# A change to a kernel

A Trainium2 kernel in raw Bass. Each change is traced through the code before it is run; then its result is given, and at the end why.

## The inputs

The reference program's inputs, by name, type and shape:

~~~text
x: float32 [6250, 256]
src: int32 [100000]
dst: int32 [100000]
L0_gnn_W1: float32 [256, 512]
L0_gnn_b1: float32 [512]
L0_gnn_W2: float32 [512, 256]
L0_gnn_b2: float32 [256]
L0_ffn_Wr: float32 [256, 8]
L0_ffn_br: float32 [8]
L0_ffn_W1: float32 [8, 256, 256]
L0_ffn_b1: float32 [8, 256]
L0_ffn_g1: float32 [8, 256]
L0_ffn_be1: float32 [8, 256]
L0_ffn_m1: float32 [8, 256]
L0_ffn_v1: float32 [8, 256]
L0_ffn_W2: float32 [8, 256, 256]
L0_ffn_b2: float32 [8, 256]
L0_ffn_g2: float32 [8, 256]
L0_ffn_be2: float32 [8, 256]
L0_ffn_m2: float32 [8, 256]
L0_ffn_v2: float32 [8, 256]
L0_ffn_Wo: float32 [8, 256, 256]
L0_ffn_bo: float32 [8, 256]
~~~

## The kernel

This version passes the check below. Parts that the changes do not touch are left out, as marked.

~~~python
from contextlib import ExitStack
import concourse.bass as bass
from concourse import mybir
F32 = mybir.dt.float32
F16 = mybir.dt.float16
I32 = mybir.dt.int32
ALU = mybir.AluOpType
ACT = mybir.ActivationFunctionType
AX = mybir.AxisListType
ENG = mybir.EngineType
P = 128
N = 6250
D = 256
KD = D // P
# ... lines 15 to 17 left out
EX = 8
BINS = -(-N // P)
LAST = N - (BINS - 1) * P
NPAD = BINS * P
EP, EF = 125, 800
SW = 1024
NBLK = SW // P
# ... lines 25 to 31 stand in the diff
NPAIR = NENT // 2
HE = NENT // 2
EPC = 10
CHUNKS = NENT // EPC
RW = 12
assert FIRST[G] == BINS and NENT % 2 == 0 and NENT == EPC * CHUNKS
SLOTS = 18
RING = SLOTS // 2
TK_SLOT = (SLOTS * D - NENT) // D
RE = (NENT - SLOTS) // 2
# ... lines 42 to 45 left out
def entry_plan():
    done = PRO_PAIRS
    plan = []
    for g in range(G):
        for e in range(EX):
# ... lines 51 to 53 left out
            places = [[] for _ in range(5)]
# ... lines 55 to 60 left out
    plan = [[[next(order) for _ in place] for place in step] for step in plan]
    assert done == NPAIR and len(flat) == NPAIR - PRO_PAIRS
    return plan
def halves_of(x):
    return 2 if GS[x // EX] > 2 else 1
# ... lines 66 to 78 left out
PADKEY = KEYBASE | (MASK << BITS) | MASK
EPS_LN = 1e-5
EPS_BN = 1e-3
WS = 64.0
# ... lines 83 to 89 stand in the diff
        def ps(name, shape, dt=F32):
            return ctx.enter_context(nc.psum_tensor(name, shape, dt))
        def sem(name):
            return ctx.enter_context(nc.semaphore(name))
        acc = sb("acc", [P, BINS, D], F32)
        accf = acc[:].rearrange("p b d -> p (b d)")
        wsp = [sb(f"wsplit{l}", [P, EX, KD, 2, D], F16) for l in range(3)]
        wrs = sb("wrs", [P, KD, 2, EX], F16)
        gbuf = sb("gbuf", [P, SLOTS, 2 * D], F16)
        onehot = sb("onehot", [P, SLOTS, P], F16)
        dsti = sb("dsti", [P, NENT], I32)
        khalf = sb("khalf", [P, SW // 2], F32)
        idle = sb("idle", [P, 2], F32)
        srel = sb("srel", [P, NENT], F32)
        bofs = sb("bofs", [1, CHUNKS, RW], I32)
# ... lines 105 to 110 stand in the diff
        bns = sb("bns", [P, 2, 2 * EX], F32)
        bnt = sb("bnt", [P, 2, 2 * EX], F32)
        ident = sb("ident", [P, P], F32)
        iota_row = sb("iota_row", [P, P], F16)
        xt = sb("xt", [P, 2, GT, D], F32)
        hs = sb("hs", [P, GT, D], F32)
        hT = sb("hT", [P, KD, GT * P], F32)
        yT = sb("yT", [P, 2, 2, KD, GT * P], F16)
        zz = sb("zz", [P, 2, 2, GT * P], F32)
        h1 = sb("h1", [P, 2, 2, KD, GT * P], F16)
        h2 = sb("h2", [P, 2, 2, KD, GT * P], F16)
        stat = sb("stat", [P, GT, 6], F32)
        mv = sb("mv", [P, GT, 2], F32)
        sd = sb("sd", [P, GT], F32)
        rstd = sb("rstd", [P, GT], F32)
        nmr = sb("nmr", [P, GT], F32)
        lg = sb("lg", [P, GT, EX], F32)
        mx = sb("mx", [P, GT], F32)
        nmx = sb("nmx", [P, GT], F32)
        ew = sb("ew", [P, GT, EX], F32)
        es = sb("es", [P, GT], F32)
        er = sb("er", [P, GT], F32)
        wn = sb("wn", [P, GT, EX], F32)
        w64 = sb("w64", [P, 2, GT, EX], F32)
        wh = sb("wh", [P, GT, EX], F16)
# ... lines 136 to 142 stand in the diff
        sums = sb("sums", [P, BINS], F32)
        nmean = sb("nmean", [P, BINS], F32)
        sqs = sb("sqs", [P, BINS], F32)
        xsd = sb("xsd", [P, BINS], F32)
        xrs = sb("xrs", [P, BINS], F32)
        xnm = sb("xnm", [P, BINS], F32)
# ... lines 149 to 157 left out
        bcol = sb("bcol", [P, 1], F32)
# ... lines 159 to 169 left out
        wst = h2[:].rearrange("p q a k n -> p (q a k n)").bitcast(F32).rearrange(
            "p (s k n) -> p s k n", s=4, k=KD)
        nst = onehot[:].rearrange("p e n -> p (e n)")[:, 0:4 * 2 * D].rearrange("p (s d) -> p s d", s=4)
# ... lines 173 to 177 left out
        cbi = nst[:, 0, 0:2 * (BINS + 1)].bitcast(I32)
        cbf = nst[:, 1, 0:2 * (BINS + 1)].bitcast(F32)
        gb32 = gbuf[:].rearrange("p s d -> p (s d)").bitcast(F32)
        iotk = gb32[:, 0:NENT]
        tk = gb32[:, SLOTS * D - NENT:SLOTS * D]
        Mm = gb32[:, 2 * NENT:3 * NENT]
        bk = hT[:].rearrange("p k n -> p (k n)")[:, 0:NENT]
# ... lines 185 to 191 left out
        xt32 = xt[:].rearrange("p a t d -> p (a t d)")
        gw1 = xt32[:, 0:KD * HID].rearrange("p (k n) -> p k n", k=KD)
        gw2 = xt32[:, 1024:1024 + KH * D].rearrange("p (k n) -> p k n", k=KH)
        w1T = hT[:].rearrange("p k n -> p (k n)").rearrange("p (c n) -> p c n", c=KH)
        b1b = yt32[:, 1024:1024 + KH * P].rearrange("p (c n) -> p c n", c=KH)
        PA = ps("PA", [P, 2, 512])
        PB = ps("PB", [P, 2, 512])
        PT = ps("PT", [P, 2, 512])
        PN = ps("PN", [P, 2, D])
        PL = ps("PL", [P, 2, D])
        SHARED = (PN, PL)
# ... lines 203 to 211 stand in the diff
            "bo_done", "bo_added", "l1_done", "l2_done", "l3_done", "z1_ready", "z2_ready", "lo1_ready", "lo2_ready",
            "y3_added", "out0", "out1", "ord_ready", "mem0")}
        wst_in = [sem(f"wst_in{i}") for i in range(4)]
        gat = [sem(f"gathered{i}") for i in range(SLOTS)]
# ... lines 216 to 222 left out
        def loads_upto(g):
            return 16 * sum(GS[i] for i in range(g % 2, g + 1, 2))
# ... lines 225 to 232 left out
        NW = 3 * EX + 1
        def piece(n):
            if n == 3 * EX:
                return Wr.rearrange("(k p) e -> p k e", p=P), EX, wrs[:, :, 0, :], wrs[:, :, 1, :]
            l, e = n // EX, n % EX
            w = (W1, W2, Wo)[l]
            return w[e].rearrange("(k p) n -> p k n", p=P), D, wsp[l][:, e, :, 0, :], wsp[l][:, e, :, 1, :]
        @block.sync
        def _(sp):
            sp.dma_start(edges[0:EP, 0, :], src.rearrange("(p n) -> p n", p=EP)).then_inc(s["edges_in"], 16)
            sp.dma_start(edges[0:EP, 1, :], dst.rearrange("(p n) -> p n", p=EP)).then_inc(s["edges_in"], 16)
            sp.wait_ge(s["mem0"], 1)
            for c in range(4):
# ... lines 246 to 251 stand in the diff
                sp.dma_start(prm[:, j, :], a.rearrange("e (k p) -> (e k) p", p=P)).then_inc(s["small_in"], 16)
            for i in range(3):
                sp.dma_start(bosb[i * EX:(i + 1) * EX, :], bo).then_inc(s["small_in"], 16)
            sp.dma_start(br1[:], br.rearrange("(a n) -> a n", a=1)).then_inc(s["small_in"], 16)
            sp.dma_start(b2r[:], gb2.rearrange("(a n) -> a n", a=1)).then_inc(s["small_in"], 16)
            with nc.allow_non_contiguous_dma(reason="512 biases, once"):
                sp.dma_start(b1c[:], gb1.rearrange("(c p) -> p c", p=P)).then_inc(s["small_in"], 16)
            def load_weights(pieces):
                for n in pieces:
                    w, width, _, _ = piece(n)
                    if n >= 4:
                        sp.wait_ge(s["whi_ready"], n - 3)
# ... lines 264 to 282 stand in the diff
                _, b = nc.values_load_multi_w_load_instructions(
# ... lines 284 to 290 stand in the diff
                    skip_runtime_bounds_check_because=IN_RANGE)
                sp.wait_ge(s["y3_added"], all_thirds(EX * g + EX - 1))
                for i in range(GS[g]):
                    sp.dma_start(out[bass.ds(b[i] * P, P), :], xt[:, g % 2, i, :]).then_inc(s[f"out{g % 2}"], 16)
            load_x(0)
            load_x(1)
            for g in range(G):
                store(g)
                if g + 2 < G:
                    sp.wait_ge(s[f"out{g % 2}"], loads_upto(g))
                    load_x(g + 2)
            for g in (G - 2, G - 1):
                sp.wait_ge(s[f"out{g % 2}"], loads_upto(g))
        @block.gpsimd
        def _(pool):
# ... lines 306 to 309 left out
            pool.memset(acc[:, BINS - 1, :], 0.0).then_inc(s["mem0"], 1)
# ... lines 311 to 325 left out
            step(pool.tensor_copy(bcol[:], pidx[:]))
# ... lines 327 to 329 left out
            step(pool.tensor_copy(iotk, tk))
            step(pool.tensor_scalar(cntb[:], cbf, -1.0, 0.5, ALU.mult, ALU.add))
            split = [0]
            def bias(ins):
# ... lines 334 to 340 stand in the diff
            bias(pool.tensor_copy(high, bosb[:]))
            bias(pool.tensor_tensor(low, bosb[:], high, ALU.subtract))
# ... lines 343 to 348 stand in the diff
                for n in pieces:
                    _, width, hi, lo = piece(n)
# ... lines 351 to 372 stand in the diff
            for k in range(NENT):
                if k == TK_SLOT or k == SLOTS:
                    pool.wait_ge(s["ord_ready"], 1)
                if k >= SLOTS and k % 2 == 0:
                    pool.wait_ge(s["ent_done"], k // 2 - RING + 1)
                pool.indirect_dma_start(gbuf[:, k % SLOTS, :], None, xn_dram,
                                        bass.IndirectOffsetOnAxis(dsti[:, k:k + 1], 0)).then_inc(gat[k % SLOTS], 16)
        @block.scalar
        def _(act):
# ... lines 382 to 389 left out
            for l in range(2):
                nc.scalar.activation(prw[:, l, 0, :], prm[:, 5 * l + 4, :], ACT.Sqrt,
                                     bias=epsbn[0:2 * EX, :]).then_inc(s["bn_sqrt"], 1)
            act.wait_ge(s["x_in"], 16 * 5)
            jk = junk[:, 0:D]
            for t in range(BINS):
# ... lines 396 to 399 left out
                nc.scalar.activation(jk, acc[:, t, :], ACT.Copy, accum_out=sums[:, t:t + 1]).then_inc(s["x_summed"], 1)
            def weights_high(pieces):
                for n in pieces:
                    _, width, hi, _ = piece(n)
                    act.wait_ge(wst_in[n % 4], 16 * (n // 4 + 1))
                    part = wst[:, n % 4, :, 0:width]
                    nc.scalar.activation(hi, part, ACT.Copy, scale=WS)
                    nc.scalar.activation(part, part, ACT.Copy, scale=WS).then_inc(s["whi_ready"], 1)
            weights_high(range(W_FIRST))
            def prep(ins):
                ins.then_inc(s["prep_act"], 1)
            for c in range(KH):
                prep(nc.scalar.activation(b1b[:, c, :], ones[:], ACT.Copy, scale=b1c[:, c:c + 1]))
            act.wait_ge(s["prep_pe"], 1)
            prep(nc.scalar.activation(w1T.rearrange("p c n -> p (c n)"), PT[:].rearrange("p a n -> p (a n)"), ACT.Copy))
            act.wait_ge(s["prep_pe"], 2)
# ... lines 416 to 421 stand in the diff
                prep(nc.scalar.activation(bnt[:, l, :], PT[:, 0, 32 * l + 16:32 * l + 32], ACT.Copy))
            act.wait_ge(s["nmean_ready"], 1)
            for t in range(BINS):
                if t:
                    act.wait_ge(s["x_squared"], t)
                else:
                    act.wait_ge(s["x_summed"], BINS)
                nc.scalar.activation(jk, acc[:, t, :], ACT.Square, bias=nmean[:, t:t + 1],
# ... lines 430 to 438 stand in the diff
                    act.wait_ge(s[f"nst_stored{t % 4}"], 16 * (t // 4))
# ... lines 440 to 445 stand in the diff
                    ordi[0:1, FIRST[g]:FIRST[g + 1]], engines=[ENG.Activation], min_val=0, max_val=BINS - 1,
                    skip_runtime_bounds_check_because=IN_RANGE)
                if g:
                    act.wait_ge(s["yT_done"], g)
                for i in range(GS[g]):
                    nc.scalar.activation(hs[:, i, :], accf[:, bass.ds(b[i] * D, D)], ACT.Copy).then_inc(s["hs_ready"], 1)
            def rows_T(g):
                w = GS[g] * P
                act.wait_ge(s["hT_done"], g + 1)
                if g:
                    act.wait_ge(s["lin_done"], g)
                for k in range(KD):
                    nc.scalar.activation(hT[:, k, 0:w], PT[:, k, 0:w], ACT.Copy).then_inc(s["hT_sb"], 1)
            def deviation(g):
                act.wait_ge(s["var_ready"], g + 1)
                nc.scalar.activation(sd[:, 0:GS[g]], mv[:, 0:GS[g], 1], ACT.Sqrt, bias=epsln[:]).then_inc(s["sd_ready"], 1)
            def normalise(g):
                act.wait_ge(s["nmr_ready"], g + 1)
                act.wait_ge(s["hT_done"], g + 1)
                for i in range(GS[g]):
                    nc.scalar.activation(hs[:, i, :], xt[:, g % 2, i, :], ACT.Identity, bias=nmr[:, i:i + 1],
                                         scale=rstd[:, i:i + 1]).then_inc(s["y_ready"], 1)
            def y_high(g):
                w = GS[g] * P
                act.wait_ge(s["yT_done"], g + 1)
                for k in range(KD):
                    nc.scalar.activation(yT[:, g % 2, 0, k, 0:w], PT[:, k, 0:w], ACT.Copy).then_inc(s["yhi_ready"], 1)
            def exps(g):
                act.wait_ge(s["max_ready"], g + 1)
                for i in range(GS[g]):
                    nc.scalar.activation(ew[:, i, :], lg[:, i, :], ACT.Exp, bias=nmx[:, i:i + 1],
                                         accum_out=es[:, i:i + 1]).then_inc(s["ex_ready"], 1)
            def weights_T(g):
                act.wait_ge(s["wT_done"], g + 1)
                nc.scalar.activation(wT[:, 0:GS[g] * P], PT[0:3 * EX, 0, 0:GS[g] * P], ACT.Copy).then_inc(s["wT_sb"], 1)
            def z1(x):
                e, w = x % EX, GS[x // EX] * P
                for h in range(2):
# ... lines 484 to 487 left out
                    nc.scalar.activation(h1[:, e % 2, 0, h, 0:w], PA[:, h, 0:w], ACT.Relu, bias=sh, scale=sc)
                    nc.scalar.activation(PA[:, h, 0:w], PA[:, h, 0:w], ACT.Relu, bias=sh,
                                         scale=sc).then_inc(s["z1_ready"], 1)
            def z2(x):
                e, w = x % EX, GS[x // EX] * P
                for h in range(2):
                    act.wait_ge(s["l2_done"], 2 * x + h + 1)
                    if x >= 2:
                        act.wait_ge(s["l3_done"], all_thirds(x - 2))
                    sc, sh = bns[:, 1, 2 * e + h:2 * e + h + 1], bnt[:, 1, 2 * e + h:2 * e + h + 1]
                    nc.scalar.activation(h2[:, e % 2, 0, h, 0:w], PB[:, h, 0:w], ACT.Relu, bias=sh, scale=sc)
                    nc.scalar.activation(PB[:, h, 0:w], PB[:, h, 0:w], ACT.Relu, bias=sh,
# ... lines 500 to 511 stand in the diff
                g, e = divmod(x, EX)
                after = g + 1 < G
                if x + 1 < EX * G:
                    z1(x + 1)
                if after:
                    if e == 5:
                        deviation(g + 1)
                    if e == 4:
                        rows_T(g + 1)
# ... lines 521 to 525 left out
                if after and e == 7:
                    exps(g + 1)
                if after and e == 3:
                    rows(g + 1)
                if after and e == 5:
                    normalise(g + 1)
        @block.vector
        def _(dve):
# ... lines 534 to 548 left out
            def batch_norm():
                np_ = [0]
                def own(ins, wait=True):
                    np_[0] += 1
                    ins.then_inc(s["prep_own"], 1)
                    if wait:
                        dve.wait_ge(s["prep_own"], np_[0])
                dve.wait_ge(s["bn_sqrt"], 2)
# ... lines 557 to 563 left out
                for l in range(2):
                    V.tensor_tensor(prw[:, l, 3, :], prw[:, l, 3, :], prm[:, 5 * l + 2, :], ALU.add).then_inc(s["prep_dve"], 1)
# ... lines 566 to 584 left out
            def schedule():
                nS = [0]
                def st(ins, wait=True):
                    nS[0] += 1
                    ins.then_inc(s["sched_dve"], 1)
                    if wait:
                        dve.wait_ge(s["sched_dve"], nS[0])
                dve.wait_ge(s["sched_pe"], 1)
# ... lines 593 to 606 left out
                dve.wait_ge(s["sched_pe"], 2)
                st(V.tensor_scalar(Lm[:], PL[0:BINS, 0, 0:BINS], sm[:, 5:6], None, ALU.is_gt))
                yield
                dve.wait_ge(s["sched_pe"], 3)
# ... lines 611 to 621 left out
                dve.wait_ge(s["sched_pe"], 4)
# ... lines 623 to 626 left out
                dve.wait_ge(s["sched_dve"], nS[0])
# ... lines 628 to 631 left out
                dve.wait_ge(s["sched_pe"], 5)
                st(V.tensor_copy(ordi[0:1, 0:BINS], PN[0:1, 0, 0:BINS]))
                for blk in range(NBLK):
                    V.tensor_scalar(PmA[:, blk * SLOTS:(blk + 1) * SLOTS], tk[:, 0:SLOTS], pcol[:, blk:blk + 1], None,
                                    ALU.is_equal).then_inc(s["firsts"], 1)
# ... lines 637 to 640 left out
            def partition_signs():
# ... lines 642 to 651 left out
                V.tensor_scalar(sgn[:], gray[:, 2:10], -2.0, 1.0, ALU.mult, ALU.add).then_inc(s["diag"], 1)
                dve.wait_ge(s["diag"], 11)
                for j in range(7):
                    V.tensor_scalar(dsg[:, j, :], ident[:], sgn[:, 1 + j:2 + j], None, ALU.mult).then_inc(s["diag"], 1)
# ... lines 656 to 665 left out
            for level in range(1, 11):
                m = 1 << level
                width = -(-EF // m) * m
                if level == 6:
                    partition_signs()
                if level == 10:
                    V.tensor_scalar(keyf[1 - cur[0]], keyf[cur[0]], sgn[:, 0:1], None, ALU.mult).then_inc(s["sorted_step"], 1)
# ... lines 673 to 683 left out
            pieces = schedule()
            for j in range(1, 8):
                for hf in range(2):
# ... lines 687 to 691 left out
                    low = khalf[:, hf * 256:hf * 256 + 256].rearrange("p (b m) -> p b m", m=h)
                    V.tensor_copy(low, a[:, :, 0:h]).then_inc(s["sorted_step"], 1)
# ... lines 694 to 705 left out
                if j == 4:
                    dve.wait_ge(s["xsd_ready"], 1)
                    V.reciprocal(xrs[:], xsd[:]).then_inc(s["xrs_ready"], 1)
# ... lines 709 to 735 left out
            dve.wait_ge(s["sched_pe"], 6)
            V.tensor_copy(pat[:, 0:SLOTS], PL[:, 1, 0:SLOTS]).then_inc(s["firsts"], 1)
            dve.wait_ge(s["firsts"], NBLK + 1)
            V.tensor_scalar(dsti[:, 0:SLOTS], pati[:, 0:SLOTS], MASK, None, ALU.bitwise_and).then_inc(s["firsts"], 1)
            dve.wait_ge(s["firsts"], NBLK + 2)
            V.tensor_scalar(dsti[:, 0:SLOTS], dsti[:, 0:SLOTS], N - 1, None, ALU.min).then_inc(s["first_ready"], 1)
            first_columns = slice(0, SLOTS)
            V.tensor_scalar(srcs[:, first_columns].bitcast(I32), pati[:, first_columns], BITS, MASK,
                            ALU.logical_shift_right, ALU.bitwise_and).then_inc(s["firsts"], 1)
            dve.wait_ge(s["firsts"], NBLK + 3)
            V.tensor_copy(srcs[:, first_columns], srcs[:, first_columns].bitcast(I32)).then_inc(s["firsts"], 1)
            dve.wait_ge(s["firsts"], NBLK + 4)
            V.scalar_tensor_tensor(out=srel[:, first_columns], in0=bk[:, first_columns], scalar=-float(P),
                                   in1=srcs[:, first_columns], op0=ALU.mult, op1=ALU.add).then_inc(s["firsts"], 1)
            for i in range(4):
                dve.wait_ge(s[f"nst_stored{i}"], 16 * ((BINS - 1 - i) // 4 + 1))
            for blk in range(2, NBLK):
                dve.wait_ge(s["sched_pe"], 6 + blk - 1)
                V.tensor_scalar(Pm[blk % 2], tk[:, SLOTS:], pcol[:, blk:blk + 1], None,
                                ALU.is_equal).then_inc(s["select"], 1)
                if blk == 3:
                    dve.wait_ge(s["firsts"], NBLK + 5)
# ... lines 758 to 760 left out
            dve.wait_ge(s["sched_pe"], 6 + NBLK)
            for i in range(2):
                V.tensor_copy(pat[:, SLOTS + i * RE:SLOTS + (i + 1) * RE], PT[:, i, 0:RE]).then_inc(s["select"], 1)
# ... lines 764 to 767 left out
            def other_rows():
# ... lines 769 to 773 left out
                V.scalar_tensor_tensor(out=srel[:, SLOTS:], in0=bk[:, SLOTS:], scalar=-float(P), in1=srcs[:, SLOTS:],
                                       op0=ALU.mult, op1=ALU.add).then_inc(s["select"], 1)
# ... lines 776 to 782 left out
            def add_pair(p, mask=True):
# ... lines 784 to 786 left out
                for i in range(2):
# ... lines 788 to 793 left out
                    V.tensor_tensor(to, to, bank(("E", p))[:, i, :], ALU.add).then_inc(s["acc_done"], 1)
# ... lines 795 to 801 left out
            def linear_add(g):
                T, par = GS[g], g % 2
                dve.wait_ge(s[f"xt_in{par}"], loads_upto(g))
                dve.wait_ge(s["lin_done"], g + 1)
                for i in range(T):
                    own(V.tensor_tensor(xt[:, par, i, :], xt[:, par, i, :], PT[:, i // 2, (i % 2) * D:(i % 2) * D + D],
                                        ALU.add), i == T - 1)
            def statistics(g, part):
                T, par = GS[g], g % 2
                for i in range(*{0: (0, T // 2), 1: (T // 2, 3 * T // 4), 2: (3 * T // 4, T)}[part]):
                    own(V.bn_stats(stat[:, i, :], xt[:, par, i, :]), i == T - 1)
                if part < 2:
                    return
                own(V.memset(idle[:, 0:1], 0.0), False)
                for i in range(T):
                    ins = V.bn_aggr(mv[:, i, :], stat[:, i, :])
                    if i == T - 1:
                        ins.then_inc(s["var_ready"], 1)
            def shift(g):
# ... lines 821 to 823 left out
                V.scalar_tensor_tensor(out=nmr[:, 0:T], in0=mv[:, 0:T, 0], scalar=-1.0, in1=rstd[:, 0:T],
                                       op0=ALU.mult, op1=ALU.mult).then_inc(s["nmr_ready"], 1)
            def y_low(g, k):
                w = GS[g] * P
                dve.wait_ge(s["yhi_ready"], g * KD + k + 1)
                V.tensor_tensor(yT[:, g % 2, 1, k, 0:w], PT[:, k, 0:w], yT[:, g % 2, 0, k, 0:w],
                                ALU.subtract).then_inc(s["ylo_ready"], 1)
            def maxima(g):
# ... lines 832 to 837 left out
                V.tensor_scalar(nmx[:, 0:T], mx[:, 0:T], -1.0, None, ALU.mult).then_inc(s["max_ready"], 1)
# ... lines 839 to 844 left out
            def router_parts(g):
# ... lines 846 to 851 left out
                V.tensor_tensor(w3[:, 0:T, EX:2 * EX], wn[:, 0:T, :], wh[:, 0:T, :], ALU.subtract).then_inc(s["w_ready"], 1)
# ... lines 853 to 862 left out
            def lo1(x, h):
                e, w = x % EX, GS[x // EX] * P
                dve.wait_ge(s["z1_ready"], 2 * x + h + 1)
                V.tensor_tensor(h1[:, e % 2, 1, h, 0:w], PA[:, h, 0:w], h1[:, e % 2, 0, h, 0:w],
                                ALU.subtract).then_inc(s["lo1_ready"], 1)
            def lo2(x, h):
                e, w = x % EX, GS[x // EX] * P
                dve.wait_ge(s["z2_ready"], 2 * x + h + 1)
                V.tensor_tensor(h2[:, e % 2, 1, h, 0:w], PB[:, h, 0:w], h2[:, e % 2, 0, h, 0:w],
                                ALU.subtract).then_inc(s["lo2_ready"], 1)
            def weigh(x, half):
                g, e = divmod(x, EX)
                T, par = GS[g], g % 2
# ... lines 876 to 882 left out
                else:
                    dve.wait_ge(s["y3_added"], third[x - 1, half])
                for i in range(2 * half, min(2 * half + 2, T)):
                    ins = V.scalar_tensor_tensor(out=xt[:, par, i, :], in0=bank(("L", x, half))[:, i % 2, :],
# ... lines 887 to 893 stand in the diff
                    for q in range(4):
                        onehots(RING + q)
                if p == PRO_AT["linear"]:
                    linear_add(0)
                    for part in range(3):
                        statistics(0, part)
# ... lines 900 to 907 left out
            for x in range(EX * G):
                g, e = divmod(x, EX)
                after = g + 1 < G
# ... lines 911 to 914 left out
                if after and e == 5:
                    statistics(g + 1, 1)
# ... lines 917 to 922 left out
                if after and e == 5:
                    statistics(g + 1, 2)
                if after and e == 6:
                    y_low(g + 1, 0)
                if after and e == 7:
# ... lines 928 to 932 left out
                lo2(x, 0)
                if e == 2 and halves_of(x) == 2:
                    biases(g, 1)
                if after and e == 5:
# ... lines 937 to 957 stand in the diff
        def _(pe):
            T_ = nc.tensor
            pa, pb = [x_[:].rearrange("p a n -> p (a n)") for x_ in (PA, PB)]
            def prep():
                pe.wait_ge(s["gnnw_in"], 32)
                pe.wait_ge(s["consts"], 18)
                for k in range(KD):
                    for c in range(KH):
                        last = T_.transpose(PT[:, c // 2, (c % 2) * D + k * P:(c % 2) * D + k * P + P],
                                            gw1[:, k, c * P:(c + 1) * P], ident[:])
                last.then_inc(s["prep_pe"], 1)
                pe.wait_ge(s["prep_act"], KH + 1)
                for m in range(KD):
                    for c in range(KH):
                        T_.matmul(PN[:, m, :], w1T[:, c, m * P:(m + 1) * P], gw2[:, c, :], start=c == 0, stop=c == KH - 1)
                pe.wait_ge(s["small_in"], 16 * 16)
                for c in range(KH):
                    T_.matmul(PL[:, 0, :], b1b[:, c, :], gw2[:, c, :], start=c == 0, stop=False)
                T_.matmul(PL[:, 0, :], ones[0:1, :], b2r[:], start=False, stop=True)
                T_.matmul(PL[:, 1, 0:EX], ones[0:1, :], br1[:], start=True, stop=True).then_inc(s["prep_pe"], 1)
                pe.wait_ge(s["prep_dve"], 2)
                for l in range(2):
                    for q in range(2):
                        last = T_.transpose(PT[:, 0, (2 * l + q) * 16:(2 * l + q) * 16 + 16], prw[:, l, 2 + q, :],
                                            ident[0:2 * EX, 0:2 * EX])
                last.then_inc(s["prep_pe"], 1)
# ... lines 984 to 997 left out
            for j in range(1, 8):
                warm(pa)
                for hf in range(2):
                    pe.wait_ge(s["sorted_step"], at(next(turn)))
                    for b in range(4 * hf, 4 * hf + 4):
                        last = T_.matmul(pa[:, b * P:(b + 1) * P], keyf[cur][:, b * P:(b + 1) * P], dsg[:, j - 1, :],
                                         start=True, stop=True)
                    last.then_inc(s["turned"], 1)
                if j == 5:
                    pe.wait_ge(s["sched_dve"], SCHED_B)
                    T_.matmul(PL[0:BINS, 0, 0:BINS], mb[:], ident[0:BINS, 0:BINS], start=True,
                              stop=True).then_inc(s["sched_pe"], 1)
                if j == 6:
                    pe.wait_ge(s["prep_act"], KH + 7)
                    pe.wait_ge(s["sched_dve"], SCHED_M)
                    for i in range(2):
                        T_.matmul(PT[:, i, 0:HE], bbc[:], Mm[0:BINS, i * HE:(i + 1) * HE], start=True, stop=True)
                        last = T_.matmul((PN, PL)[i][:].rearrange("p a d -> p (a d)")[:, 0:HE], dbc[:],
                                         Mm[0:BINS, i * HE:(i + 1) * HE], start=True, stop=True)
                    last.then_inc(s["sched_pe"], 1)
                if j == 7:
                    pe.wait_ge(s["sched_dve"], SCHED_T)
                    T_.matmul(PN[:, 0, 0:BINS], bbc[:], Rm[:], start=True, stop=True).then_inc(s["sched_pe"], 1)
                cur = (cur + j) % 2
                warm(pb)
                for hf in range(2):
                    pe.wait_ge(s["sorted_step"], at(next(turn)))
                    for b in range(4 * hf, 4 * hf + 4):
                        last = T_.transpose(pb[:, b * P:(b + 1) * P], keyf[cur][:, b * P:(b + 1) * P], ident[:])
                    last.then_inc(s["turned"], 1)
                if j == 2:
                    prep()
                if j == 4:
                    pe.wait_ge(s["b12_ready"], 1)
                    pe.wait_ge(s["counted"], BINS + 1)
                    T_.matmul(PL[0:BINS, 0, 0:1], cnt[:, 0:BINS], ones[:, 0:1], start=True, stop=True)
                    T_.matmul(PL[0:BINS, 0, 1:2], cnt[:, 1:BINS + 1], ones[:, 0:1], start=True,
                              stop=True).then_inc(s["sched_pe"], 1)
                if j == 5:
                    pe.wait_ge(s["sched_dve"], SCHED_B + 1)
                    T_.matmul(PL[0:BINS, 1, 0:2], Lm[:], sm[:, 3:5], start=True, stop=True).then_inc(s["sched_pe"], 1)
            pe.wait_ge(s["firsts"], NBLK)
            warm(pb)
            pe.wait_ge(s["sorted_step"], next(turn))
            for blk in range(NBLK):
                last = T_.matmul(PL[:, 1, 0:SLOTS], keyf[SORTED_IN][:, blk * P:(blk + 1) * P],
                                 PmA[:, blk * SLOTS:(blk + 1) * SLOTS], start=blk == 0, stop=blk == NBLK - 1)
            last.then_inc(s["sched_pe"], 1)
            for blk in range(NBLK):
                pe.wait_ge(s["select"], blk + 1)
                for i in range(2):
                    last = T_.matmul(PT[:, i, 0:RE], keyf[SORTED_IN][:, blk * P:(blk + 1) * P],
                                     Pm[blk % 2][:, i * RE:(i + 1) * RE], start=blk == 0, stop=blk == NBLK - 1)
                last.then_inc(s["sched_pe"], 1)
            def evicted(user):
# ... lines 1053 to 1055 left out
                last = users[at_ - 2]
                if last[0] == "E":
                    pe.wait_ge(s["acc_done"], 2 * last[1] + 2)
                else:
                    pe.wait_ge(s["y3_added"], third[last[1], last[2]])
            def entries(p):
# ... lines 1062 to 1064 left out
                for i in range(2):
# ... lines 1066 to 1068 left out
                    T_.matmul(to[:, i, :], onehot[:, m, :], gbuf[:, m, 0:D], start=True, stop=False)
                    last = T_.matmul(to[:, i, :], onehot[:, m, :], gbuf[:, m, D:2 * D], start=False, stop=True)
                last.then_inc(s["ent_done"], 1)
            def rows_T(g):
                pe.wait_ge(s["hs_ready"], FIRST[g + 1])
                if g:
                    pe.wait_ge(s["bo_added"], bias_halves(g))
                for i in range(GS[g]):
                    for k in range(KD):
                        last = T_.transpose(PT[:, k, i * P:(i + 1) * P], hs[:, i, k * P:(k + 1) * P], ident[:])
                last.then_inc(s["hT_done"], 1)
            def linear(g):
# ... lines 1081 to 1088 stand in the diff
                for i in range(GS[g]):
                    for k in range(KD):
                        last = T_.transpose(PT[:, k, i * P:(i + 1) * P], hs[:, i, k * P:(k + 1) * P], ident[:])
                last.then_inc(s["yT_done"], 1)
            def logits(g):
                pe.wait_ge(s["yhi_ready"], g * KD + KD)
                pe.wait_ge(s["ylo_ready"], g * KD + KD)
                for i in range(GS[g]):
                    n = 0
                    for k in range(KD):
                        for wp, yp in PASSES:
                            last = T_.matmul(PT[:, 0, i * EX:(i + 1) * EX], yT[:, g % 2, yp, k, i * P:(i + 1) * P],
                                             wrs[:, k, wp, :], start=n == 0, stop=n == 5)
                            n += 1
                last.then_inc(s["lg_done"], 1)
            def weights_T(g):
                pe.wait_ge(s["w_ready"], g * 3 + 3)
                for i in range(GS[g]):
                    last = T_.transpose(PT[0:3 * EX, 0, i * P:(i + 1) * P], w3[:, i, :], ident[:])
                last.then_inc(s["wT_done"], 1)
            def biases(g):
                pe.wait_ge(s["wT_sb"], g + 1)
                for i in range(GS[g]):
                    last = T_.matmul(PT[:, i // 2, (i % 2) * D:(i % 2) * D + D], wT[:, i * P:(i + 1) * P], bo3[:],
                                     start=True, stop=True)
                last.then_inc(s["bo_done"], 1)
            def L1(x, h):
# ... lines 1116 to 1120 left out
                for k in range(KD):
                    for wp, yp in PASSES:
                        last = T_.matmul(PA[:, h, 0:w], wsp[0][:, e, k, wp, h * P:(h + 1) * P],
                                         yT[:, g % 2, yp, k, 0:w], start=n == 0, stop=n == 5)
                        n += 1
                last.then_inc(s["l1_done"], 1)
            def L2(x, h):
# ... lines 1128 to 1135 left out
                for k in range(KD):
                    for wp, yp in PASSES:
                        last = T_.matmul(PB[:, h, 0:w], wsp[1][:, e, k, wp, h * P:(h + 1) * P],
                                         h1[:, e % 2, yp, k, 0:w], start=n == 0, stop=n == 5)
                        n += 1
                last.then_inc(s["l2_done"], 1)
            def L3(x, half):
# ... lines 1143 to 1149 left out
                for i in range(2 * half, min(2 * half + 2, GS[g])):
                    n = 0
                    for k in range(KD):
                        for wp, yp in PASSES:
                            last = T_.matmul(to[:, i % 2, :], h2[:, e % 2, yp, k, i * P:(i + 1) * P],
# ... lines 1155 to 1160 stand in the diff
                    rows_T(0)
                if p == PRO_AT["linear"]:
                    linear(0)
                if p == PRO_AT["y_T"]:
                    y_T(0)
            pe.wait_ge(s["wlo_ready"], NW)
# ... lines 1167 to 1169 left out
            for x in range(EX * G):
                g, e = divmod(x, EX)
                after = g + 1 < G
                if x + 1 < EX * G:
# ... lines 1174 to 1185 stand in the diff
                    y_T(g + 1)
                if e == 2:
                    biases(g)
                if x:
                    L3(x - 1, 0)
# ... lines 1191 to 1201 stand in the diff
                    entries(p)
                if after and e == 6:
                    logits(g + 1)
            for half in range(2):
# ... lines 1206 to 1209 left out
PRO_AT = {"rows_T": 9, "linear": 10, "shift": 11, "y_T": 12, "y_low": 13}
PLACES = {0: (), 1: (2,), 2: (0, 3), 3: (0, 2, 4), 4: (0, 1, 2, 4), 5: (0, 1, 2, 3, 4)}
SCHED_B = 11
SCHED_M = SCHED_B + 9
SCHED_T = SCHED_M + 5
# ... lines 1215 to 1221 stand in the diff
def kernel(**inputs):
    import numpy as _np
    import concourse.bacc as _bacc
    from concourse import mybir as _mybir
# ... lines 1226 to 1231 left out
    for name in names:
        a = _np.ascontiguousarray(inputs[name])
        arrays[f"in_{name}"] = a
        aps[name] = nc.dram_tensor(f"in_{name}", a.shape, _mybir.dt.from_np(a.dtype), kind="ExternalInput").ap()
    out = nc.dram_tensor("out_0", (NPAD, D), _mybir.dt.float32, kind="ExternalOutput").ap()
# ... lines 1237 to 1239 left out
~~~

## The check

Each version is built for the chip and then run in the instruction-level simulator with its race detector on. The run must end, and the outputs must be finite and agree with the reference within bounds. A version can fail by a data race, a semaphore race, a deadlock, NaN or inf, wrong values, a read of memory that it has not written, or a refusal by the build. The simulator fills memory that was never written with NaN and refuses most reads of bytes that still belong to an earlier tile.

## Change 1, to the kernel above

~~~diff
--- before.py
+++ after.py
@@ -25,7 +25,7 @@
 TILES = -(-E_EDGES // P)
 BOUND = TILES + BINS - 1
 GT = 4
-GS = [1, 2, 3, 3] + [GT] * 10
+GS = [1, 2, 3, 3] + [GT] * 9 + [3, 1]
 G = len(GS)
 FIRST = [sum(GS[:g]) for g in range(G + 1)]
 NENT = BOUND
@@ -83,7 +83,7 @@
 BN_NAMES = ["b1", "g1", "be1", "m1", "v1", "b2", "g2", "be2", "m2", "v2"]
 def build(nc, x, src, dst, gW1, gb1, gW2, gb2, Wr, br, bn, W1, W2, Wo, bo, out):
     xn_dram = nc.dram_tensor("xn_hilo", (NPAD, 2 * D), F16, kind="Internal").ap()
-    xb_dram = nc.dram_tensor("x_plus_bias", (NPAD, D), F32, kind="Internal").ap()
+    x_dram = nc.dram_tensor("x_whole_bins", (NPAD, D), F32, kind="Internal").ap()
     with ExitStack() as ctx:
         def sb(name, shape, dt):
             return ctx.enter_context(nc.sbuf_tensor(name, shape, dt))
@@ -105,6 +105,11 @@
         ordi = sb("ordi", [1, 64], I32)
         W12 = sb("W12", [P, KD, D], F32)
         b12 = sb("b12", [P, D], F32)
+        b3w = sb("b3w", [3, D], F32)
+        b3m = sb("b3m", [3, D], F32)
+        b3 = sb("b3", [3, D], F16)
+        b3r = sb("b3r", [3, 2], F32)
+        ones3 = sb("ones3", [3, P], F16)
         bosb = sb("bosb", [3 * EX, D], F32)
         bo3 = sb("bo3", [3 * EX, D], F16)
         brb = sb("brb", [P, EX], F32)
@@ -136,7 +141,7 @@
         w3 = sb("w3", [P, GT, 3 * EX], F32)
         wT = sb("wT", [3 * EX, GT * P], F16)
         lowrow = sb("lowrow", [3 * EX, 2], F32)
-        xst = sb("xst", [P, 2, D], F32)
+        bolow = sb("bolow", [3 * EX, D], F32)
         junk = sb("junk", [P, EF], F16)
         cntb = sb("cntb", [P, BINS + 1], F32)
         cnt = sb("cnt", [P, BINS + 1], F32)
@@ -203,9 +208,9 @@
         s = {n: sem(n) for n in (
             "edges_in", "x_in", "gnnw_in", "small_in", "consts", "keys", "sorted_step", "turned", "diag",
             "srcf_ready", "counted", "x_summed", "nmean_ready", "x_squared", "var_ready", "xsd_ready", "xrs_ready",
-            "xnm_ready", "xb_ready", "xn_ready", "xnhi_ready", "xnlo_ready", "xst_stored", "nst_stored0", "nst_stored1",
-            "nst_stored2", "nst_stored3", "xst_stored1", "whi_ready", "wlo_ready",
-            "prep_pe", "prep_dve", "prep_act", "firsts", "first_ready", "prep_own", "bn_sqrt", "sched_dve", "sched_pe", "b12_ready",
+            "xnm_ready", "x_stored", "xn_ready", "xnhi_ready", "xnlo_ready", "nst_stored0", "nst_stored1",
+            "nst_stored2", "nst_stored3", "whi_ready", "wlo_ready",
+            "prep_pe", "prep_dve", "prep_act", "firsts", "first_ready", "prep_own", "bn_sqrt", "sched_dve", "sched_pe", "b12_ready", "b3_const", "b3_part", "b3_high", "b3_rest",
             "oh_ready", "select", "own", "nmr_ready", "max_ready", "bo_split", "ent_done", "acc_done",
             "xt_in0", "xt_in1", "hs_ready", "hT_done", "hT_sb", "lin_done", "sd_ready", "y_ready",
             "yT_done", "yhi_ready", "ylo_ready", "lg_done", "ex_ready", "w_ready", "wT_done", "wT_sb",
@@ -246,6 +251,11 @@
                 sp.dma_start(acc[:, 12 * c:12 * c + 12, :], x[12 * c * P:(12 * c + 12) * P, :].rearrange(
                     "(t p) d -> p t d", p=P)).then_inc(s["x_in"], 16)
             sp.dma_start(acc[0:LAST, BINS - 1, :], x[(BINS - 1) * P:N, :]).then_inc(s["x_in"], 16)
+            sp.wait_ge(s["x_in"], 16 * 5)
+            for c in range(4):
+                sp.dma_start(x_dram[12 * c * P:(12 * c + 12) * P, :].rearrange("(t p) d -> p t d", p=P),
+                             acc[:, 12 * c:12 * c + 12, :]).then_inc(s["x_stored"], 16)
+            sp.dma_start(x_dram[(BINS - 1) * P:NPAD, :], acc[:, BINS - 1, :]).then_inc(s["x_stored"], 16)
             sp.dma_start(gw1, gW1.rearrange("(k p) n -> p k n", p=P)).then_inc(s["gnnw_in"], 16)
             sp.dma_start(gw2, gW2.rearrange("(k p) n -> p k n", p=P)).then_inc(s["gnnw_in"], 16)
             for j, a in enumerate(bn):
@@ -264,19 +274,12 @@
                         sp.wait_ge(s["wlo_ready"], n - 3)
                     sp.dma_start(wst[:, n % 4, :, 0:width], w).then_inc(wst_in[n % 4], 16)
             load_weights(range(W_FIRST + 4))
-            for t in range(BINS + LN_LAG):
-                if t < BINS:
-                    sp.wait_ge(s["xb_ready"], t + 1)
-                    sp.dma_start(xb_dram[t * P:(t + 1) * P, :], xst[:, t % 2, :]).then_inc(
-                        s["xst_stored" if t % 2 == 0 else "xst_stored1"], 16)
-                if t >= LN_LAG:
-                    u = t - LN_LAG
-                    sp.wait_ge(s["xnhi_ready"], u + 1)
-                    sp.wait_ge(s["xnlo_ready"], u + 1)
-                    sp.dma_start(xn_dram[u * P:(u + 1) * P, :], nst[:, u % 4, :]).then_inc(s[f"nst_stored{u % 4}"], 16)
+            for t in range(BINS):
+                sp.wait_ge(s["xnhi_ready"], t + 1)
+                sp.wait_ge(s["xnlo_ready"], t + 1)
+                sp.dma_start(xn_dram[t * P:(t + 1) * P, :], nst[:, t % 4, :]).then_inc(s[f"nst_stored{t % 4}"], 16)
             load_weights(range(W_FIRST + 4, NW))
-            sp.wait_ge(s["xst_stored"], 16 * 25)
-            sp.wait_ge(s["xst_stored1"], 16 * 24)
+            sp.wait_ge(s["x_stored"], 16 * 5)
             sp.wait_ge(s["ord_ready"], 1)
             sp.wait_ge(s["prep_pe"], 3)
             def load_x(g):
@@ -284,7 +287,7 @@
                     ordi[0:1, FIRST[g]:FIRST[g + 1]], engines=[ENG.SP], min_val=0, max_val=BINS - 1,
                     skip_runtime_bounds_check_because=IN_RANGE)
                 for i in range(GS[g]):
-                    sp.dma_start(xt[:, g % 2, i, :], xb_dram[bass.ds(b[i] * P, P), :]).then_inc(s[f"xt_in{g % 2}"], 16)
+                    sp.dma_start(xt[:, g % 2, i, :], x_dram[bass.ds(b[i] * P, P), :]).then_inc(s[f"xt_in{g % 2}"], 16)
             def store(g):
                 _, b = nc.values_load_multi_w_load_instructions(
                     ordi[0:1, FIRST[g]:FIRST[g + 1]], engines=[ENG.SP], min_val=0, max_val=BINS - 1,
@@ -334,7 +337,7 @@
                 split[0] += 1
                 ins.then_inc(s["bo_split"], 1)
                 pool.wait_ge(s["bo_split"], split[0])
-            high, low = nst[0:3 * EX, 2, 0:D], xst[0:3 * EX, 0, :]
+            high, low = nst[0:3 * EX, 2, 0:D], bolow[:]
             pool.wait_ge(s["small_in"], 16 * 16)
             bias(pool.tensor_scalar(lowrow[:, 1:2], bcol[0:3 * EX, :], 2 * EX - 0.5, None, ALU.is_gt))
             bias(pool.tensor_scalar(lowrow[:, 0:1], lowrow[:, 1:2], -1.0, 1.0, ALU.mult, ALU.add))
@@ -343,6 +346,9 @@
             bias(pool.tensor_scalar(low, low, lowrow[:, 1:2], None, ALU.mult))
             bias(pool.tensor_scalar(bosb[:], high, lowrow[:, 0:1], None, ALU.mult))
             bias(pool.tensor_tensor(bo3[:], bosb[:], low, ALU.add))
+            pool.memset(ones3[:], 1.0).then_inc(s["b3_const"], 1)
+            for i in range(2):
+                pool.tensor_scalar(b3r[:, i:i + 1], bcol[0:3, :], i + 0.5, None, ALU.is_gt).then_inc(s["b3_const"], 1)
             pool.wait_ge(s["x_summed"], BINS)
             pool.tensor_scalar(nmean[:], sums[:], -1.0 / D, None, ALU.mult).then_inc(s["nmean_ready"], 1)
             def weights_low(pieces):
@@ -351,22 +357,17 @@
                     pool.wait_ge(s["whi_ready"], n + 1)
                     pool.tensor_tensor(lo, wst[:, n % 4, :, 0:width], hi, ALU.subtract).then_inc(s["wlo_ready"], 1)
             weights_low(range(W_FIRST))
-            pool.wait_ge(s["b12_ready"], 1)
-            for t in range(BINS + LN_LAG):
-                if t < BINS:
-                    if t >= 2:
-                        pool.wait_ge(s["xst_stored" if t % 2 == 0 else "xst_stored1"], 16 * (t // 2))
-                    pool.tensor_tensor(xst[:, t % 2, :], acc[:, t, :], b12[:], ALU.add).then_inc(s["xb_ready"], 1)
-                if t == LN_LAG - 1:
-                    pool.wait_ge(s["xrs_ready"], 1)
-                    pool.wait_ge(s["nmean_ready"], 1)
-                    pool.tensor_tensor(xnm[:], nmean[:], xrs[:], ALU.mult).then_inc(s["xnm_ready"], 1)
-                if t >= LN_LAG:
-                    u = t - LN_LAG
-                    pool.wait_ge(s["xnhi_ready"], u + 1)
-                    pool.tensor_tensor(nst[:, u % 4, D:2 * D], acc[:, u, :], nst[:, u % 4, 0:D],
-                                       ALU.subtract).then_inc(s["xnlo_ready"], 1)
-            weights_low(range(W_FIRST, NW))
+            pool.wait_ge(s["b3_high"], 1)
+            pool.tensor_tensor(b3w[:], b12[0:3, :], b3m[:], ALU.subtract).then_inc(s["b3_rest"], 1)
+            pool.wait_ge(s["xrs_ready"], 1)
+            pool.wait_ge(s["nmean_ready"], 1)
+            pool.tensor_tensor(xnm[:], nmean[:], xrs[:], ALU.mult).then_inc(s["xnm_ready"], 1)
+            for t in range(BINS):
+                pool.wait_ge(s["xnhi_ready"], t + 1)
+                pool.tensor_tensor(nst[:, t % 4, D:2 * D], acc[:, t, :], nst[:, t % 4, 0:D],
+                                   ALU.subtract).then_inc(s["xnlo_ready"], 1)
+            pool.wait_ge(s["b3_high"], 2)
+            pool.tensor_tensor(b3w[:], b3w[:], b3m[:], ALU.subtract).then_inc(s["b3_rest"], 1)
             for i in range(4):
                 pool.wait_ge(s[f"nst_stored{i}"], 16 * ((BINS - 1 - i) // 4 + 1))
             pool.wait_ge(s["first_ready"], 1)
@@ -416,6 +417,13 @@
             prep(nc.scalar.activation(W12[:], PN[:], ACT.Copy))
             prep(nc.scalar.activation(brb[:], PL[:, 1, 0:EX], ACT.Copy))
             nc.scalar.activation(b12[:], PL[:, 0, :], ACT.Copy).then_inc(s["b12_ready"], 1)
+            act.wait_ge(s["b12_ready"], 1)
+            act.wait_ge(s["b3_const"], 3)
+            def b3_high(values, i):
+                nc.scalar.activation(b3[:], values, ACT.Copy).then_inc(s["b3_part"], 1)
+                act.wait_ge(s["b3_part"], i + 1)
+                nc.scalar.activation(b3m[:], b3[:], ACT.Copy, scale=b3r[:, i:i + 1]).then_inc(s["b3_high"], 1)
+            b3_high(b12[0:3, :], 0)
             act.wait_ge(s["prep_pe"], 3)
             for l in range(2):
                 prep(nc.scalar.activation(bns[:, l, :], PT[:, 0, 32 * l:32 * l + 16], ACT.Copy))
@@ -430,9 +438,11 @@
                                      accum_out=sqs[:, t:t + 1]).then_inc(s["x_squared"], 1)
             act.wait_ge(s["x_squared"], BINS)
             nc.scalar.activation(xsd[:], sqs[:], ACT.Sqrt, bias=epsln[:], scale=1.0 / D).then_inc(s["xsd_ready"], 1)
+            act.wait_ge(s["b3_rest"], 1)
+            b3_high(b3w[:], 1)
             act.wait_ge(s["xnm_ready"], 1)
+            act.wait_ge(s["x_stored"], 16 * 5)
             for t in range(BINS):
-                act.wait_ge(s["xb_ready"], t + 1)
                 nc.scalar.activation(acc[:, t, :], acc[:, t, :], ACT.Identity, bias=xnm[:, t:t + 1],
                                      scale=xrs[:, t:t + 1]).then_inc(s["xn_ready"], 1)
                 if t >= 4:
@@ -440,6 +450,8 @@
                 act.wait_ge(s["xn_ready"], t + 1)
                 nc.scalar.activation(nst[:, t % 4, 0:D], acc[:, t, :], ACT.Copy).then_inc(s["xnhi_ready"], 1)
             weights_high(range(W_FIRST, NW))
+            act.wait_ge(s["b3_rest"], 2)
+            nc.scalar.activation(b3[:], b3w[:], ACT.Copy).then_inc(s["b3_part"], 1)
             def rows(g):
                 act.wait_ge(s["acc_done"], min(2 * pairs_for(g), NENT))
                 _, b = nc.values_load_multi_w_load_instructions(
@@ -500,12 +512,12 @@
                                          scale=sc).then_inc(s["z2_ready"], 1)
             act.wait_ge(s["ord_ready"], 1)
             act.wait_ge(s["xnlo_ready"], BINS)
-            act.wait_ge(s["wlo_ready"], NW)
             rows(0)
             rows_T(0)
             deviation(0)
             normalise(0)
             y_high(0)
+            act.wait_ge(s["wlo_ready"], NW)
             exps(0)
             z1(0)
             for x in range(EX * G):
@@ -887,7 +899,15 @@
                                                  scalar=w64[:, par, i, e:e + 1],
                                                  in1=xt[:, par, i, :], op0=ALU.mult, op1=ALU.add)
                 ins.then_inc(s["y3_added"], 1)
+            def weights_low(pieces):
+                for n in pieces:
+                    _, width, hi, lo = piece(n)
+                    dve.wait_ge(s["whi_ready"], n + 1)
+                    dve.wait_ge(s["wlo_ready"], n)
+                    V.tensor_tensor(lo, wst[:, n % 4, :, 0:width], hi, ALU.subtract).then_inc(s["wlo_ready"], 1)
             for p in range(PRO_PAIRS):
+                if 2 <= p < 2 + NW - W_FIRST:
+                    weights_low([W_FIRST + p - 2])
                 add_pair(p, p >= 4)
                 if p == 3:
                     other_rows()
@@ -937,21 +957,21 @@
                     shift(g + 1)
                 if after and e == 6:
                     y_low(g + 1, 1)
-                if after and e == 4:
-                    linear_add(g + 1)
                 for p in plan[x][3]:
                     add_pair(p)
                 if e == 0:
                     router(g)
+                lo2(x, 1)
                 if after and e == 4:
-                    statistics(g + 1, 0)
-                lo2(x, 1)
+                    linear_add(g + 1)
                 if e == 0:
                     router_parts(g)
                 if x:
                     weigh(x - 1, 1)
                 for p in plan[x][4]:
                     add_pair(p)
+                if after and e == 4:
+                    statistics(g + 1, 0)
             for half in range(2):
                 weigh(EX * G - 1, half)
         @block.tensor
@@ -1081,8 +1101,10 @@
                 pe.wait_ge(s["hT_sb"], g * KD + KD)
                 for i in range(GS[g]):
                     for k in range(KD):
-                        last = T_.matmul(PT[:, i // 2, (i % 2) * D:(i % 2) * D + D], hT[:, k, i * P:(i + 1) * P],
-                                         W12[:, k, :], start=k == 0, stop=k == KD - 1)
+                        T_.matmul(PT[:, i // 2, (i % 2) * D:(i % 2) * D + D], hT[:, k, i * P:(i + 1) * P],
+                                  W12[:, k, :], start=k == 0, stop=False)
+                    last = T_.matmul(PT[:, i // 2, (i % 2) * D:(i % 2) * D + D], ones3[:], b3[:],
+                                     start=False, stop=True)
                 last.then_inc(s["lin_done"], 1)
             def y_T(g):
                 pe.wait_ge(s["y_ready"], FIRST[g + 1])
@@ -1155,6 +1177,7 @@
                                              wsp[2][:, e, k, wp, :], start=n == 0, stop=n == 5)
                             n += 1
                 last.then_inc(s["l3_done"], 1)
+            pe.wait_ge(s["b3_part"], 3)
             for p in range(PRO_PAIRS):
                 entries(p)
                 if p == PRO_AT["rows_T"]:
@@ -1174,12 +1197,12 @@
                     L1(x + 1, 0)
                 for p in plan[x][0]:
                     entries(p)
-                if after and e == 4:
-                    rows_T(g + 1)
                 if x + 1 < EX * G:
                     L1(x + 1, 1)
                 for p in plan[x][1]:
                     entries(p)
+                if after and e == 4:
+                    rows_T(g + 1)
                 if e == 1:
                     weights_T(g)
                 if after and e == 6:
@@ -1191,11 +1214,11 @@
                 L2(x, 0)
                 for p in plan[x][2]:
                     entries(p)
-                if after and e == 4:
-                    linear(g + 1)
                 L2(x, 1)
                 for p in plan[x][3]:
                     entries(p)
+                if after and e == 4:
+                    linear(g + 1)
                 if x:
                     L3(x - 1, 1)
                 for p in plan[x][4]:
@@ -1215,7 +1238,6 @@
 W_FIRST = 12
 WARM_GAP = 10
 WARM_N = 10
-LN_LAG = 3
 PASSES = [(0, 0), (0, 1), (1, 0)]
 LOCAL_CUR = 56 % 2
 SORTED_IN = (56 + 28 + 70) % 2
~~~

### Trace

1. The hunks, in order.
- `GS`: the last groups become 3 and 1, so `G` goes from 14 to 15.
- `xb_dram` becomes `x_dram`.
- New SBUF: `b3w`, `b3m`, `b3`, `b3r`, `ones3`, `bolow`. `xst` goes.
- Semaphores: `x_stored`, `b3_const`, `b3_part`, `b3_high`, `b3_rest` in; `xb_ready`, `xst_stored`, `xst_stored1` out.
- SP: five stores `acc` to `x_dram`; the lagged loop becomes a plain `xn_dram` loop; the final waits become `x_stored`; `load_x` reads `x_dram`.
- GpSimd: `low` is now `bolow`; `ones3` and `b3r` are made; the bias loop goes; two `b3w` subtractions are added; `weights_low(range(W_FIRST, NW))` goes.
- ScalarE: `b3_high` twice, a last `b3` write after `weights_high(range(W_FIRST, NW))`, an `x_stored` wait, and the `wlo_ready` `NW` wait moved after `y_high(0)`.
- VectorE: `weights_low` for pieces 12 to 24 inside the prologue at `p` = 2 to 14; `linear_add` and `statistics(g + 1, 0)` move later.
- TensorE: a third matmul into the `linear` group, `pe.wait_ge(s["b3_part"], 3)` before the prologue, `rows_T` and `linear` later.
- `LN_LAG` goes.

2. `GS`: 1+2+3+3 = 9, plus 36, plus 4 = 49. `BINS` is 49 (48·128 = 6144, 106 rows left), so `FIRST[G] == BINS` holds. A group of one tile already exists as group 0, so `weigh(x, 1)` with an empty range is met there as well. The guard in lines 876 to 882 is left out; the same function serves x = 0 to 7 through `weigh(x - 1, 1)`. The inner lines of `entry_plan` are left out, so its placement over 120 steps cannot be counted.

3. `x_dram`: is every row written before `load_x`? Chunks c = 0..3 cover rows 0 to 6143, and the last DMA covers 6144 to 6271. `acc`'s tail rows were zeroed by the memset that `mem0` announces before any load. Five increments of 16 make 80, which SP awaits as `16 * 5`. ScalarE overwrites `acc` in place only after `act.wait_ge(s["x_stored"], 16 * 5)`, so the stores read whole values.

4. The three-way split. `b3r` column 0 is [0,1,1] and column 1 is [0,0,1], from `bcol` = partition number. First `b3` = f16(b) and `b3m` = [0,hi,hi]; `b3w` = [b, b-hi, b-hi]. Second `b3` = [hi,mid,mid] and `b3m` = [0,0,mid]; `b3w` row 2 becomes b-hi-mid. The last write gives [hi,mid,lo]. `ones3` [3,128] against `b3` [3,256] sums these onto every row, which is the bias.

5. Are these accesses ordered? The second `b3` write follows `b3_rest` ≥ 1, which follows `b3_high` ≥ 1, the instruction that read `b3`. GpSimd's second write of `b3w` follows `b3_high` ≥ 2, reached after `b3_part` 2, whose instruction read `b3w`. The last `b3` write follows `b3_rest` ≥ 2. Increments of `b3_part` are 1, 2, 3 on one engine, and TensorE awaits 3. No race here.

6. The new matmul: operands in SBUF from partition 0, output 256 fp32 columns in the accumulation opened by `start=k == 0`. It is legal by the Trainium skill on PSUM, which lets later matmuls without the first flag add where bits are set. The group's last tile also carries `lin_done`. Semaphores grow by two. SBUF grows by about 1.8 KiB; no total can be formed.

7. The removed GpSimd block: who raises `wlo_ready` beyond 12? GpSimd still runs `weights_low(range(W_FIRST))`, so it reaches 12. Further increments come only from VectorE, in `if 2 <= p < 2 + NW - W_FIRST: weights_low([W_FIRST + p - 2])`. Piece 12 is therefore split at p = 2, piece 20 at p = 10, piece 24 at p = 14.

8. SP's side. `load_weights(range(W_FIRST + 4))` loads pieces 0 to 15; piece 15 needs `wlo_ready` 12, which is met. After the `xn_dram` loop, piece 16 needs `sp.wait_ge(s["wlo_ready"], n - 3)`, that is 13: VectorE at p = 2.
For `xt`: piece 24 needs 21, given at the start of p = 10, and `load_x(0)` follows it, just ahead of `linear_add(0)` at p = 10. Taken alone, that closes without a cycle.

9. ScalarE's side. `weights_high(range(W_FIRST, NW))` does pieces 12 to 15 at once, since they are loaded. Piece 16 does `act.wait_ge(wst_in[n % 4], 16 * (n // 4 + 1))`: `wst_in[0]` ≥ 80, the fifth load into slot 0, which is SP's piece 16. So ScalarE stands there until `wlo_ready` is 13. The third `b3_part` increment comes after this whole call.

10. TensorE's side. `pe.wait_ge(s["b3_part"], 3)` stands before `for p in range(PRO_PAIRS): entries(p)`. No `entries(p)`, not even p = 0, is issued until ScalarE has passed piece 24.

11. Can VectorE reach p = 2 without TensorE? At p = 0 the new guard is false and `add_pair(p, p >= 4)` runs. It adds `bank(("E", p))[:, i, :]` into `acc`, the PSUM result of `entries(0)`. Its waits are in lines 784 to 786 and 788 to 793, left out. The value comes only from `entries(p)`, whose completion is `last.then_inc(s["ent_done"], 1)`; the code that passes must hold VectorE on it, otherwise the read would be unordered. So VectorE halts at p = 0, two pairs short of the first `weights_low`.

12. The ring: VectorE at p = 0 awaits `entries(0)`; TensorE awaits `b3_part` 3; ScalarE awaits the load of piece 16; SP awaits `wlo_ready` 13; that awaits VectorE at p = 2. Is there another exit? GpSimd no longer splits piece 12, `W_FIRST` stays 12, `wst` has four slots, and the `b3` increments cannot come earlier on ScalarE's stream. No schedule breaks it. Step 8's closing is beside the point, since p = 10 is never reached.

13. The remaining places, briefly. The later `wlo_ready` `NW` wait on ScalarE still precedes `z1(0)` and every `z2`; `z2` writes over `wst` in `h2`. In the main loop, `linear` after `L2(x, 1)` and `linear_add` after `lo2(x, 1)` agree in order, and `L3(x - 1, 1)` and `weigh(x - 1, 1)` follow on both sides. `statistics(g + 1, 0)` still precedes part 1 at e = 5.

14. Weighing: the ring of step 12 is met in the prologue on every schedule, with no race found before it. The only unseen link is `add_pair`'s wait, which the data flow demands. The forecast is a hang: the instructions wait on each other for ever.

Verdict before the run: it deadlocks (chance of passing: 3 in 100).

### Result

The version deadlocked.

~~~text
DeadlockException: Deadlock detected!
simulate(): machine quiescent with 17 timeline(s) still parked — deadlock:
  core 0 I-1480: parked on SemWait { wait: SyncWait { sync_type: semaphore, id: 148, ant_name: Some("ent_done"), wait_mode: sem_ge_imm, wait_value: Some(1), wait_reg: None }, receive_overhead_ns: 8 }
  core 0 I-19323: parked on SemWait { wait: SyncWait { sync_type: semaphore, id: 139, ant_name: Some("b3_part"), wait_mode: sem_ge_imm, wait_value: Some(3), wait_reg: None }, receive_overhead_ns: 12 }
  core 0 I-273: parked on SemWait { wait: SyncWait { sync_type: semaphore, id: 127, ant_name: Some("wlo_ready"), wait_mode: sem_ge_imm, wait_value: Some(13), wait_reg: None }, receive_overhead_ns: 0 }
  core 0 I-30254: parked on SemWait { wait: SyncWait { sync_type: semaphore, id: 148, ant_name: Some("ent_done"), wait_mode: sem_ge_imm, wait_value: Some(1), wait_reg: None }, receive_overhead_ns: 11 }
  core 0 I-4893: parked on SemWait { wait: SyncWait { sync_type: semaphore, id: 180, ant_name: Some("wst_in0"), wait_mode: sem_ge_imm, wait_value: Some(80), wait_reg: None }, receive_overhead_ns: 8 }
[cut]
~~~

## Trying a fix

Step 12 found this ring. In the message, cut after five entries, `b3_part` at 3 is TensorE's wait, `wst_in0` at 80 ScalarE's and `wlo_ready` at 13 SP's; the two `ent_done` waits at 1 fit GpSimd and VectorE. Only `linear` reads `b3`, so the wait belongs directly before `linear(0)`.

~~~diff
--- before.py
+++ after.py
@@ -1178,5 +1178,4 @@
                             n += 1
                 last.then_inc(s["l3_done"], 1)
-            pe.wait_ge(s["b3_part"], 3)
             for p in range(PRO_PAIRS):
                 entries(p)
@@ -1184,4 +1183,5 @@
                     rows_T(0)
                 if p == PRO_AT["linear"]:
+                    pe.wait_ge(s["b3_part"], 3)
                     linear(0)
                 if p == PRO_AT["y_T"]:
~~~

Pairs 0 to 9 no longer need `b3`. VectorE can finish `add_pair(9)` and split piece 20 at p = 10, giving `wlo_ready` 21; piece 24 then loads, ScalarE writes the last `b3`, and `rows(0)` can serve `rows_T(0)`. The new wait still precedes the first read of `b3`. The risks are a left-out count, such as `PRO_PAIRS` below 15, and a race or late ring that the hang hid. A pass is more likely than not. Chance of passing: 77 in 100.

The patched version passed the check.

The run confirms that the ring is gone and that no second fault stops the simulator; the patched version was not run on a chip. It cures the fault and gives up no part of the change. "Only `linear` reads `b3`" and "the first read of `b3`" hold on TensorE alone: ScalarE reads it earlier for `b3m`. The value of `PRO_PAIRS` is in a left-out line; the pass bears out that it is at least 15, since `wlo_ready` would otherwise never reach `NW`. By the printed code, the ring would also open if the last `b3` write went before `weights_high(range(W_FIRST, NW))`.

## Why change 1 failed

The rule comes from the code: a wait must not depend, through other streams, on work that can start only after what the wait holds back. Before change 1 GpSimd ran `weights_low(range(W_FIRST, NW))` itself, ahead of its gathers, and TensorE had no `b3_part` wait. These are the program's own semaphore waits, so a chip would hang too; the Trainium skill on debugging hangs names unsatisfiable waits as a cause.

The trace in hindsight. The forecast was right. Step 12 decided it, on steps 7 to 11. Step 11 inferred VectorE's wait for pair 0 from left-out lines of `add_pair`; the run supports it, though the message names no engine. Step 2 left the guard in `weigh` and the plan of `entry_plan` open; the patched version keeps the same `GS` and passes, so both doubts are settled for the simulator. Step 8's closing at p = 10, beside the point while the ring stood, is what the patched version relies on.

To carry over. When work that frees a buffer ring moves to another engine's later loop, follow each refill wait through every stream to that loop. Check that no new wait ahead of the loop's producer needs an increment queued behind the refills.
